# A change to a kernel

A Trainium2 kernel in raw Bass. Each change is traced through the code before it is run; then its result is given, and at the end why.

## The inputs

From the reference program:

~~~python
kernel_name = 'mk_xattn_ffn_d2_seqx_r8_87b434'
~~~

The reference program's inputs, by name, type and shape:

~~~text
x: float32 [32, 64, 512]
ctx_4096: float32 [32, 64, 512]
L0_xattn_Wq: float32 [512, 4096]
L0_xattn_bq: float32 [4096]
L0_xattn_Wkv: float32 [512, 2048]
L0_xattn_bkv: float32 [2048]
L0_xattn_Wo: float32 [4096, 512]
L0_xattn_bo: float32 [512]
L0_ffn_gate_w: float32 [512, 8]
L0_ffn_up_w: float32 [512, 1024]
L0_ffn_down_w: float32 [1024, 512]
L0_ffn_fc1_w: float32 [512, 256]
L0_ffn_fc2_w: float32 [256, 512]
L0_ffn_expert_w: float32 [256, 256]
L0_ffn_ln_gamma: float32 [512]
L0_ffn_ln_beta: float32 [512]
L1_xattn_wq: float32 [512, 512]
L1_xattn_wk: float32 [128, 512]
L1_xattn_wv: float32 [128, 512]
L1_xattn_wo: float32 [512, 512]
L1_xattn_ln_w: float32 [512]
L1_ffn_W_gate: float32 [512, 8]
L1_ffn_b_gate: float32 [8]
L1_ffn_W_e: float32 [8, 512, 512]
L1_ffn_b_e: float32 [8, 512]
~~~

## The kernel

This version passes the check below. Parts that the changes do not touch are left out, as marked.

~~~python
from collections import namedtuple
from contextlib import ExitStack
import concourse.bass as bass
from concourse import mybir
F32 = mybir.dt.float32
F16 = mybir.dt.float16
U32 = mybir.dt.uint32
ACT = mybir.ActivationFunctionType
ALU = mybir.AluOpType
AX = mybir.AxisListType
ds = bass.ds
P = 128
D = 512
KC = D // P
NTOK = 32 * 64
NT = NTOK // P
NC = 4
# ... lines 18 to 30 left out
PS = 64.0
SC0 = UN2 * P ** -0.5
SC1 = UN2 * HD1 ** -0.5
# ... lines 34 to 37 left out
def w(eng, sem, value):
    if not (isinstance(value, int) and value <= 0):
        eng.wait_ge(sem, value)
Place = namedtuple("Place", "qs PT ks qT kT V E PP on onh oT yn b_q b_kv b_tq b_tk b_s b_tp b_pv b_to b_y")
WQ, UP0, UP1, SMALL, DN0, DN1, FC2KV, WO = range(8)
PIECES = (WQ, UP0, UP1, SMALL, DN0, DN1, FC2KV, WO, 8, 9, 12, 13, 10, 11, 14, 15)
def build(nc, x, ctxT, wB, wX, biasB, bo, gam, bet, lnw, be, bg, w_split, out):
    with ExitStack() as stack:
        def sb(name, cols, dt=F16):
            return stack.enter_context(nc.sbuf_tensor(name, [P, cols], dt))[:, :]
        def sem(name):
            return stack.enter_context(nc.semaphore(name))
        banks = [stack.enter_context(nc.psum_tensor(f"bank{i}", [P, 512], F32))[:, :] for i in range(8)]
        banks16 = [b.bitcast(F16) for b in banks]
        X = sb("X", NT * D, F32).rearrange("p (t d) -> p t d", t=NT)
# ... lines 53 to 56 left out
        AW = sb("AW", 10240)
# ... lines 58 to 60 left out
        ident = sb("ident", P)
# ... lines 62 to 68 left out
        smx = sb("smx", 3 * 16, F32)
# ... lines 70 to 95 left out
        PPb = AW[:, 2048:4096].rearrange("p (k s m) -> p k s m", s=2, m=64)
        PTb = AW[:, 4096:6144]
# ... lines 98 to 133 left out
        REST = Place(qs=heads(R4[:, 4096:6144]), PT=R4[:, 4096:6144], ks=kheads(R4[:, 6144:7168]), qT=qturned(R4[:, 7168:9216]),
                     kT=kturned(R4[:, 9216:10240]), V=vhalves(R4[:, 10240:10752]), E=exps(R4[:, 10752:12800].bitcast(F32)),
                     PP=phalves(R2[:, 16384:18432]), on=R4[:, 12800:13312].bitcast(F32), onh=ohalves(R5[:, 0:512]),
                     oT=oturned(R5[:, 512:1024]), yn=yn, b_q=0, b_kv=1, b_tq=(4, 5), b_tk=6, b_s=(0, 1),
                     b_tp=((4, 5), (4, 5)), b_pv=6, b_to=7, b_y=0)
        TILE1 = REST._replace(qT=qturned(R3[:, 3072:4096].bitcast(F16)), kT=kturned(R3[:, 1024:1536].bitcast(F16)),
                              PP=phalves(R3[:, 2048:3072].bitcast(F16)), onh=ohalves(R2[:, 16384:17408].bitcast(F32)),
                              oT=oturned(R2[:, 17408:18432].bitcast(F32)), yn=R3[:, 2560:3072], b_tq=(5, 0), b_tk=1)
        yn2 = R3[:, 1536:2048]
        y_last = R2[:, 15360:16384].bitcast(F32)
        T20 = parts(R1, 0, KC, P)
        TILE0 = Place(qs=heads(R1[:, 1024:3072]), PT=R1[:, 1024:3072], ks=kheads(R1[:, 3072:4096]), qT=qturned(R1[:, 4096:6144]),
                      kT=kturned(R1[:, 6144:7168]), V=vhalves(R1[:, 7168:7680]), E=exps(R3[:, 0:1024]),
# ... lines 147 to 152 stand in the diff
            return REST
        raw_in = [sem("raw_in0"), sem("raw_in1")]
        x_in = [sem(f"x_in{c}") for c in range(NC)]
        const_in, gb_in, out_done = sem("const_in"), sem("gb_in"), sem("out_done")
        be_in = {e: sem(f"be_in{e}") for e in range(0, NE, 2)}
        w_scaled, w_hi, w_lo = sem("w_scaled"), sem("w_hi"), sem("w_lo")
        w0_hi, w0_lo = sem("w0_hi"), sem("w0_lo")
        kv0_in, q0_in, o0_in, ctx0_in, bias_in = (sem(n) for n in ("kv0_in", "q0_in", "o0_in", "ctx0_in", "bias_in"))
        ctx_hi, ctx_lo = sem("ctx_hi"), sem("ctx_lo")
        id_zero, id_ready, bias_ready, bo_added = sem("id_zero"), sem("id_ready"), sem("bias_ready"), sem("bo_added")
        n_bn, n_mv, n_arg, n_ln, n_r0, n_a, n_a2, n_b, n_r = (sem("n_" + s) for s in "bn mv arg ln r0 a a2 b r".split())
        n_xn, n_hi, n_lo, n_turned, n_stored = (sem("n_" + s) for s in "xn hi lo turned stored".split())
# ... lines 165 to 171 stand in the diff
        g_mm, g_top, g_sum = sem("g_mm"), sem("g_top"), sem("g_sum")
        f_mm, f_rt, f_y, f_t, f_g, f_b, f_add = (sem("f_" + s) for s in "mm rt y t g b add".split())
        y_bn, y_mv, y_arg, y_ln, y_r0, y_a, y_a2, y_b, y_r = (sem("y_" + s) for s in "bn mv arg ln r0 a a2 b r".split())
        a_q, a_qhi, a_qlo, a_kv, a_kvhi, a_klo, a_kdup = (sem("a_" + s) for s in "q qhi qlo kv kvhi klo kdup".split())
        q_in, k_in, pr_in = [sem("q_in0"), sem("q_in1")], sem("k_in"), sem("pr_in")
        a_tq, a_tqev, a_tk, a_tkev = (sem("a_" + s) for s in "tq tqev tk tkev".split())
        b_s, b_max, b_sub, b_exp, b_sum, b_rec, b_phi, b_plo = (
            sem("b_" + s) for s in "s max sub exp sum rec phi plo".split())
        b_t, b_tev, b_o, b_on, b_ohi, b_olo = (sem("b_" + s) for s in "t tev o on ohi olo".split())
        a_to, a_toev, a_y, a_add = (sem("a_" + s) for s in "to toev y add".split())
        r_mm, r_lg, r_top, r_idx, r_f, r_m1, r_m2, r_mask = (sem("r_" + s) for s in "mm lg top idx f m1 m2 mask".split())
        e_mm, e_bias, e_rel, e_acc, x_done = (sem(s) for s in "e_mm e_bias e_rel e_acc x_done".split())
        z_ready = sem("z_ready")
        st_out = sem("st_out")
        z0_ready = sem("z0_ready")
        up_in, fc1_in, ex_in, dn_in, fc2_in = (sem(n) for n in ("up_in", "fc1_in", "ex_in", "dn_in", "fc2_in"))
        wq_in, wkv_in, wo_in, g1_in = sem("wq_in"), sem("wkv_in"), sem("wo_in"), sem("g1_in")
        we_in = [sem(f"we_in{e}") for e in range(NE)]
        waits_passed = sem("waits_passed")
# ... lines 191 to 196 left out
        def attn_stat(n):
            return n * 2 + 30 if not isinstance(n, int) or n > 1 else (28, 33)[n]
        def ffn_stat(n):
            return n * 2 + 35 if not isinstance(n, int) or n < NT - 2 else 48 + n
        def attn_turn(n):
            return n * 2 + 31 if not isinstance(n, int) or n > 0 else 28
        def chunk_first(c):
            return c * TC + NT + TC + (1 if c == 2 else 0)
        def tile_root(n):
            return 7 if isinstance(n, int) and n == attn_stat(0) else n - 24
        def chunk_root_of(c):
            return c + 6 if c == 2 else c + 5
        def ffn_turn(n):
            return n * 2 + 34 if not isinstance(n, int) or n < NT - 1 else 63
# ... lines 211 to 215 left out
        def _(sp):
            def x_chunk(c):
                sp.dma_start(X[:, c * TC:(c + 1) * TC, :],
# ... lines 219 to 223 left out
            def kp(k):
                return k[1] if isinstance(k, tuple) else k % 2
# ... lines 226 to 249 left out
            def spare(k, x, conv_before):
                piece(k, wX[ds(x, 1)].rearrange("a p n -> (a p) n") if not isinstance(x, int) else wX[x], conv_before)
            def store(x, conv):
                sp.wait_ge(w_lo, conv + 1)
                dst = w_split[ds(x, 1)].rearrange("a p n -> (a p) n") if not isinstance(x, int) else w_split[x]
# ... lines 255 to 312 left out
            sp.wait_ge(b_s, 4)
# ... lines 314 to 324 left out
            def turn_q(n):
                sp.wait_ge(a_qlo, n + 1)
                sp.wait_ge(b_s, n * 2)
# ... lines 328 to 332 left out
            def turn_p(n, b):
                sp.wait_ge(b_plo, n * 2 + b + 1)
                sp.wait_ge(b_o, n * 2 + b)
                sp.dma_start_transpose(blocks(REST.PT), REST.PP.rearrange("p k s m -> p (k s m)")).then_inc(pr_in, 16)
            def store_out(n):
                sp.wait_ge(x_done, n + 1)
                sp.dma_start(out[n * P:(n + 1) * P, :], X[:, n, :]).then_inc(out_done, 16)
# ... lines 340 to 352 left out
        def _(pool):
            g = nc.gpsimd
            g.memset(ident, 0.0).then_inc(id_zero, 1)
            pool.wait_ge(id_zero, 1)
            g.affine_select(out=ident, in_=ident, compare_op=ALU.not_equal, fill=1.0, base=0,
# ... lines 358 to 360 left out
            def split(conv, src, hi, lo, scale=WS, row_scale=None):
                if row_scale is None:
                    g.tensor_scalar(src, src, scale, 1.0, ALU.mult, ALU.mult).then_inc(w_scaled, 1)
                else:
                    for k in range(KC):
                        last = g.tensor_scalar(src[:, k * D:(k + 1) * D], src[:, k * D:(k + 1) * D],
                                               row_scale[:, k:k + 1], scale, ALU.mult, ALU.mult)
                    last.then_inc(w_scaled, 1)
                alone(pool, w_scaled, conv + 1)
                g.tensor_scalar(hi, src, 1.0, 1.0, ALU.mult, ALU.mult).then_inc(w_hi, 1)
                pool.wait_ge(w_hi, conv + 1)
                rest(src, hi, lo)
            def rest(src, hi, lo):
                for a in range(0, src.shape[1], FINE):
                    q = slice(a, a + FINE)
                    last = g.tensor_tensor(lo[:, q], src[:, q], hi[:, q], ALU.subtract)
# ... lines 377 to 386 left out
            def add_bo(c):
                pool.wait_ge(y_add, (c + 1) * TC)
                for t in range(c * TC, (c + 1) * TC):
                    g.tensor_tensor(X[:, t, :], X[:, t, :], bob, ALU.add).then_inc(bo_added, 1)
# ... lines 391 to 394 left out
            g.tensor_scalar(biases, biases, WS, 1.0, ALU.mult, ALU.mult).then_inc(bias_ready, 1)
# ... lines 396 to 400 left out
            def spare_piece(conv, slot, arrivals, stored, row_scale=None):
                alone(pool, raw_in[slot], arrivals * 16)
                src, hi, lo = raw[:, slot, :], staged[:, 0:2048], staged[:, 2048:4096]
                if row_scale is None:
                    g.tensor_scalar(src, src, WS, 1.0, ALU.mult, ALU.mult).then_inc(w_scaled, 1)
                else:
                    for k in range(KC):
                        last = g.tensor_scalar(src[:, k * D:(k + 1) * D], src[:, k * D:(k + 1) * D],
                                               row_scale[:, k:k + 1], WS, ALU.mult, ALU.mult)
# ... lines 410 to 413 left out
                g.tensor_scalar(hi, src, 1.0, 1.0, ALU.mult, ALU.mult).then_inc(w_hi, 1)
# ... lines 415 to 451 left out
            def add_experts(n):
                for e in range(1, NE):
# ... lines 454 to 456 left out
                    g.tensor_tensor(acc, acc, tmp[:, e % 2, :], ALU.add).then_inc(e_acc, 1)
                pool.wait_ge(e_acc, n * (NE - 1) + NE - 1)
                xt = X[:, ds(n, 1), :].rearrange("p a d -> p (a d)")
                g.tensor_tensor(xt, xt, acc, ALU.add).then_inc(x_done, 1)
# ... lines 461 to 463 left out
        def newton(dve, s, k, n, sem_r0, sem_a, sem_a2, sem_b, sem_r):
            v_, r0, a_, b_, r_ = (s[:, m * k:(m + 1) * k] for m in (0, 2, 3, 4, 5))
            dve.wait_ge(sem_r0, n + 1)
            nc.vector.tensor_tensor(a_, v_, r0, ALU.mult).then_inc(sem_a, 1)
            dve.wait_ge(sem_a, n + 1)
            nc.vector.tensor_tensor(b_, a_, r0, ALU.mult).then_inc(sem_a2, 1)
            dve.wait_ge(sem_a2, n + 1)
            nc.vector.tensor_scalar(a_, b_, -0.5, 1.5, ALU.mult, ALU.add).then_inc(sem_b, 1)
            dve.wait_ge(sem_b, n + 1)
            nc.vector.tensor_tensor(r_, r0, a_, ALU.mult).then_inc(sem_r, 1)
            dve.wait_ge(sem_r, n + 1)
        def root(act, s, k, n, sem_arg, sem_ln, sem_r0):
# ... lines 476 to 478 left out
            nc.scalar.activation(s[:, 2 * k:3 * k], s[:, k:2 * k], ACT.Exp, scale=-0.5).then_inc(sem_r0, 1)
# ... lines 480 to 486 left out
        def chunk_var(dve, c, first=None):
# ... lines 488 to 492 left out
            nc.vector.tensor_scalar(croot[:, 0:TC], cmv[:, :, 1], EPS, None, ALU.add).then_inc(n_arg, 1)
# ... lines 494 to 497 left out
        def chunk_xn(dve, n, t, xt, buf):
            if t >= 2:
                dve.wait_ge(n_lo, n - 1)
            nc.vector.tensor_scalar(buf[:, t % 2, :], xt, cmv[:, t, 0:1], croot[:, 5 * TC + t:5 * TC + t + 1],
                                    ALU.subtract, ALU.mult).then_inc(n_xn, 1)
        def tile_lo(dve, n, par, src, turned=None):
            dve.wait_ge(n_hi, n + 1)
            w(dve, n_turned, n - 1 if turned is None else turned)
            nc.vector.tensor_tensor(xs[:, par, 1, :], src, xs[:, par, 0, :], ALU.subtract).then_inc(n_lo, 1)
        def tile_hi(act, n, par, src, turned=None):
            act.wait_ge(n_xn, n + 1)
            w(act, n_turned, n - 1 if turned is None else turned)
            nc.scalar.activation(xs[:, par, 0, :], src, ACT.Copy).then_inc(n_hi, 1)
        def tile_turn(pe, n, par, bank, stored):
            pe.wait_ge(n_lo, n + 1)
            w(pe, n_stored, stored)
            for sk in range(2 * KC):
                last = pe.transpose(banks16[bank][:, sk * P:(sk + 1) * P],
                                    xs[:, par, sk // KC, (sk % KC) * P:(sk % KC + 1) * P], ident)
            last.then_inc(n_turned, 1)
        def tile_store(act, n, bank, dst):
            act.wait_ge(n_turned, n + 1)
            nc.scalar.activation(dst, banks16[bank][:, 0:2 * KC * P].rearrange("p (a n) -> p a n", a=2 * KC),
                                 ACT.Copy).then_inc(n_stored, 1)
        def norm_stats(dve, n, par, xt, rms=False):
# ... lines 523 to 527 left out
            nc.vector.tensor_scalar(s[:, 8:9], s[:, 7:8], 1.0 + EPS if rms else 1.0, EPS * EPS if rms else EPS,
                                    ALU.mult, ALU.add).then_inc(n_arg, 1)
        def norm_root(act, n, par):
            root(act, stat[:, 16 * par + 8:16 * par + 14], 1, tile_root(n), n_arg, n_ln, n_r0)
        def norm_apply(dve, n, par, xt, buf):
            s = stat[:, 16 * par:16 * par + 16]
            newton(dve, s[:, 8:14], 1, tile_root(n), n_r0, n_a, n_a2, n_b, n_r)
            nc.vector.tensor_scalar(buf, xt, s[:, 6:7], s[:, 13:14], ALU.subtract, ALU.mult).then_inc(n_xn, 1)
        def n_is_first(n):
            return isinstance(n, int) and n == 0
        def has(n, back):
            return not isinstance(n, int) or 0 <= n - back < NT
        def x_tile(n):
            return X[:, n, :] if isinstance(n, int) else X[:, ds(n, 1), :].rearrange("p a d -> p (a d)")
        @block.tensor
        def _(pe):
# ... lines 544 to 556 left out
            def b_proj(s, c, par, j, place=None):
                n = s * 6 + (j if place is None else place)
                w(pe, p_lo, n - 1)
                if isinstance(s, int) and 0 < s < NC and j == 4:
                    pe.wait_ge(ctx_lo, s + 1)
                if j < 5:
                    W_ = WBq[par] if j < 4 else WBkv[par]
                    src = XT if j < 4 else CT
                    cols = slice(j * P, (j + 1) * P) if j < 4 else slice(0, P)
# ... lines 566 to 569 left out
                        last = group3(banks[1][:, t * P:(t + 1) * P],
                                      [(lambda p, k=k: CT[:, c, p, k, t * P:(t + 1) * P],
                                        lambda p, k=k: WBkv[par][:, p, k, P:2 * P]) for k in range(KC)], None)
                    last.then_inc(p_mm, 1)
            def b_scores(s, hf):
                for blk in range(8):
                    b, hp = 4 * hf + blk // 2, blk % 2
                    last = group3(banks[2 + hf][:, blk * 64:(blk + 1) * 64],
# ... lines 578 to 591 stand in the diff
                    pe.wait_ge(o_lo, s * 4 + jb - 1)
                elif not (isinstance(s, int) and s == 0):
                    pe.wait_ge(y_add, s * 4 + jb - 1)
                out_v = banks[6 + jb % 2].rearrange("p (h b l) -> p h b l", h=HG, b=2)
                for bb in range(2):
                    b = 2 * jb + bb
                    for p in range(2):
                        last = pe.matmul(out_v[:, :, bb, :], V[:, b, p, :],
                                         PTb[:, b * 256:(b + 1) * 256], start=(p == 0), stop=(p == 1))
                last.then_inc(o_mm, 1)
            def b_out(s, par, t):
                pe.wait_ge(o_lo, s * 4 + (3 if t == 0 else 4))
                if isinstance(s, int) and s == 0 and t == 0:
# ... lines 605 to 615 left out
            def ffn_job(c, q):
# ... lines 617 to 619 left out
                if isinstance(c, int) and c == 0 and kind != UP:
# ... lines 621 to 631 left out
            def b_step(s, c, par, last, norm=None, split=None):
                def turn(t):
                    if norm is not None:
                        tile_turn(pe, norm + t, t % 2, 2 + t % 2, norm + t - 1)
                pe.wait_ge(p_lo, 6 if isinstance(s, int) and s == 0 else s * 6 + 5)
                b_scores(s, 0)
                b_scores(s, 1)
                early = isinstance(s, int) and s < 2
                def out(t):
                    if not (isinstance(s, int) and s <= 2):
                        b_out(s - 1, par if c > 0 else 1 - par, t)
# ... lines 643 to 650 stand in the diff
                    turn(1)
                    b_pv(s, 2)
                    b_pv(s, 3)
                    b_out(s, par, 0)
                    b_out(s, par, 1)
                    turn(2)
                    turn(3)
                    b_out(s, par, 2)
# ... lines 659 to 661 left out
                def proj(j):
                    b_proj(s + 1, (c + 1) % NC, par if c < NC - 1 else 1 - par, j)
                if split is not None:
                    pe.wait_ge(w_lo, split)
                out(0)
                out(1)
                proj(0)
                out(2)
# ... lines 670 to 677 stand in the diff
                proj(4)
                b_pv(s, 2)
                b_pv(s, 3)
                proj(5)
                if early:
                    for t in range(TC):
                        b_out(s, par, t)
                        if t % 2 == 0:
                            turn(t)
                            turn(t + 1)
# ... lines 688 to 691 left out
            for place, j in enumerate(FIRST):
# ... lines 693 to 712 left out
            def ffn_down(c, t):
                if t >= 2:
                    pe.wait_ge(f_y, c * TC + t - 1)
                tt = slice(t * P, (t + 1) * P)
                if t == 0 and isinstance(c, int):
# ... lines 718 to 723 left out
            def ffn_fc2(t):
                tt = slice(t * P, (t + 1) * P)
                group3(banks[7 if t % 2 == 0 else 3], [(lambda p, k=k: eoT[:, p, k, tt], lambda p, k=k: Wfc2[:, p, k, :])
                                                       for k in range(2)], f_mm)
            def ffn_chunk(c):
# ... lines 729 to 739 left out
                for t in range(TC):
                    if ahead and t == 1:
                        pe.wait_ge(a_qlo, 1)
# ... lines 743 to 747 left out
                    ffn_fc2(t)
                    if ahead and t == 2:
                        pe.wait_ge(n_stored, n + 3)
                        turn_k(0)
                    if t < 2:
                        for u in (2 * t, 2 * t + 1):
                            tile_turn(pe, n + u, u % 2, 4 + u % 2, n + (u - 1))
                pe.wait_ge(n_stored, n + TC)
# ... lines 756 to 761 stand in the diff
            def turn_q(n):
                pe.wait_ge(a_qlo, n + 1)
                pl = home(n)
                for t in range(16):
                    bank, k = pl.b_tq[t // 8], t % 8
                    last = pe.transpose(banks16[bank][:, k * P:(k + 1) * P],
                                        pl.qs[:, 2 * t:2 * t + 2].rearrange("p h s d -> p (h s d)"), ident)
                last.then_inc(a_tq, 1)
            def turn_k(n):
                pe.wait_ge(a_kdup, n + 1)
                for g in range(NG):
                    last = pe.transpose(banks16[home(n).b_tk][:, g * P:(g + 1) * P], home(n).ks[:, g].rearrange("p j s d -> p (j s d)"), ident)
                last.then_inc(a_tk, 1)
            def scores(n, b):
                if b == 0:
                    w(pe, a_add, n)
                    pe.wait_ge(a_kvhi, n + 1)
                    pe.wait_ge(a_klo, n + 1)
                    if n < 2:
                        pe.wait_ge(a_tqev, n + 1)
# ... lines 782 to 796 stand in the diff
            def turn_p(n, b):
                pe.wait_ge(b_plo, n * 2 + b + 1)
                if b == 1:
                    pe.wait_ge(b_tev, n * 2 + 1)
                for blk in range(16):
                    last = pe.transpose(banks16[home(n).b_tp[b][blk // 8]][:, (blk % 8) * P:(blk % 8 + 1) * P],
                                        home(n).PP[:, blk].rearrange("p s m -> p (s m)"), ident)
                last.then_inc(b_t, 1)
            def weigh_v(n, b):
                if n < 2:
                    pe.wait_ge(b_tev, n * 2 + b + 1)
# ... lines 808 to 811 left out
                pl = home(n)
                for blk in range(16):
                    g = blk % NG
                    for p in range(2):
                        last = pe.matmul(banks[pl.b_pv][:, blk * 16:(blk + 1) * 16], pl.PT[:, blk * P:(blk + 1) * P],
                                         pl.V[:, b, p, g * 16:(g + 1) * 16], start=(p == 0), stop=(p == 1))
                last.then_inc(b_o, 1)
            def turn_o(n):
                pe.wait_ge(b_olo, n * 2 + 2)
                for b in range(2):
                    for p in range(2):
                        for q in range(2):
                            k = b * 4 + p * 2 + q
                            last = pe.transpose(banks16[home(n).b_to][:, k * P:(k + 1) * P], home(n).onh[:, b, p, q * P:(q + 1) * P], ident)
# ... lines 826 to 831 stand in the diff
                pe.wait_ge(n_stored, ffn_turn(n) + 1)
                group3(banks[7][:, 0:NE], [(lambda p, k=k: tt[:, p, k, :], lambda p, k=k: Wg1[:, p, k, :])
                                           for k in range(KC)], r_mm)
            def expert(n, e, tt):
                if isinstance(n, int) and n == 0:
                    pe.wait_ge(we_in[e], 16)
                    pe.wait_ge(f_y, NT)
                if not (isinstance(n, int) and n == 0 and e < 2):
# ... lines 840 to 945 left out
        def _(act):
            sc = nc.scalar
# ... lines 948 to 950 left out
            def w0_part(dst, src):
                sc.activation(dst, src, ACT.Copy, scale=WS).then_inc(w0_hi, 1)
# ... lines 953 to 955 left out
            sc.activation(CT[:, 0, 0].rearrange("p k n -> p (k n)"), raw[:, 1, :], ACT.Copy).then_inc(ctx_hi, 1)
            chunk_root(act, 0)
            def bias_col(g, a):
                return biases[:, ds(g + a, 1)] if not isinstance(g, int) else biases[:, g + a:g + a + 1]
            def proj_hi(s, g, j, place=None):
                alone(act, p_mm, s * 6 + (j if place is None else place) + 1)
                if j < 4:
                    sc.activation(qT[:, 0, :, j, :], banks[j % 2].rearrange("p (b l) -> p b l", l=64), ACT.Identity, bias=bias_col(g * HG, j)).then_inc(p_hi, 1)
                elif j == 4:
                    sc.activation(kT[:, 0, :], banks[0], ACT.Identity, bias=bias_col(g, 32)).then_inc(p_hi, 1)
                else:
                    v = banks[1].rearrange("p (t d) -> p t d", t=TC)
                    for odd in range(2):
                        for half in range(2):
                            last = sc.activation(V[64 * half:64 * half + 64, odd:BC:2, 0, :],
                                                 v[64 * odd:64 * odd + 64], ACT.Copy, scale=UN)
                    last.then_inc(p_hi, 1)
            def o_part(s, g, jb):
                alone(act, o_mm, s * 4 + jb + 1)
                sc.activation(oT[:, 0, :, jb * P:(jb + 1) * P], banks[6 + jb % 2].rearrange("p (h n) -> p h n", h=HG), ACT.Identity,
                              bias=bias_col(g, 40)).then_inc(o_hi, 1)
            def b_step(s, g, gn, last, norm=None):
# ... lines 978 to 983 left out
                def turned_x(t):
                    if norm is not None and norm < NT:
                        x_turned(norm + t, t)
                    elif norm is not None:
                        tile_store(act, norm + t, 2 + t % 2, T1[:, :, :, t * P:(t + 1) * P].rearrange("p s k n -> p (s k) n"))
                def exp(hf):
                    act.wait_ge(s_sub, s * 2 + hf + 1)
                    e = Eb[:, 8 * hf:8 * hf + 8, :]
# ... lines 992 to 1009 stand in the diff
                    o_part(s, g, 1)
                    turned_x(0)
                    turned_x(1)
                    o_part(s, g, 2)
                    o_part(s, g, 3)
                    hi(2)
                    hi(3)
                    turned_x(2)
                    turned_x(3)
                    return
                early = isinstance(s, int) and s < NC - 1
                exp(0)
                exp(1)
                if early:
                    proj(0)
                phi(0)
# ... lines 1026 to 1039 stand in the diff
                o_part(s, g, 0)
                o_part(s, g, 1)
                hi(0)
                proj(4)
                hi(1)
                o_part(s, g, 2)
                o_part(s, g, 3)
                proj(5)
# ... lines 1048 to 1053 left out
            def q0_half(h):
                cols = slice(256 * h, 256 * h + 256)
# ... lines 1056 to 1095 left out
            def job(c, q):
                kind, m = JOBS[q]
                act.wait_ge(u_mm, c * 12 + q + 1)
                if kind == UP:
                    sc.activation(rel[:, m % 2, :], banks[q % 2], ACT.Relu, scale=UN).then_inc(u_rel, 1)
                    act.wait_ge(u_sq, c * 8 + m + 1)
                    sc.activation(hT[:, 0, m, :], h32, ACT.Copy).then_inc(u_hi, 1)
                else:
                    dst = (xlT if kind == FC1 else eoT)[:, 0, m, :]
                    sc.activation(dst, banks[q % 2], ACT.Copy, scale=UN).then_inc(u_hi, 1)
# ... lines 1106 to 1141 left out
            def expert(n, e):
# ... lines 1143 to 1147 left out
                sc.activation(dst, tmp[:, e % 2, :], ACT.Relu, scale=msk[:, 16 + e:17 + e]).then_inc(e_rel, 1)
            def project_hi(n):
                pl = home(n)
                act.wait_ge(a_q, n + 1)
                q = banks[pl.b_q].rearrange("p (h d) -> p h d", h=32)
                sc.activation(pl.qs[:, :, 0, :], q, ACT.Copy)
                sc.activation(pl.qs[:, :, 2, :], q, ACT.Copy).then_inc(a_qhi, 1)
                act.wait_ge(a_kv, n + 1)
                k = banks[pl.b_kv][:, 0:P].rearrange("p (g d) -> p g d", g=NG)
                sc.activation(pl.ks[:, :, 0, 0, :], k, ACT.Copy)
                sc.activation(pl.ks[:, :, 0, 1, :], k, ACT.Copy)
                for b in range(2):
                    for half in range(2):
                        last = sc.activation(pl.V[64 * half:64 * half + 64, b, 0, :],
                                             banks[pl.b_kv][64 * b:64 * b + 64, P:2 * P], ACT.Copy, scale=UN)
                last.then_inc(a_kvhi, 1)
            def turned_q(n):
                pl = home(n)
                act.wait_ge(a_tq, n + 1)
                for h in range(2):
                    last = sc.activation(pl.qT[:, :, 8 * h:8 * h + 8, :].rearrange("p b t l -> p t b l"),
                                         banks16[pl.b_tq[h]].rearrange("p (t b l) -> p t b l", t=8, b=2), ACT.Copy)
                last.then_inc(a_tqev, 1)
            def turned_k(n):
                act.wait_ge(a_tk, n + 1)
# ... lines 1173 to 1185 stand in the diff
                    act.wait_ge(b_o, n * 2 + 1)
                for h in range(2):
                    last = sc.activation(home(n).PT[:, h * 1024:(h + 1) * 1024], banks16[home(n).b_tp[b][h]], ACT.Copy)
                last.then_inc(b_tev, 1)
            def out_hi(n, b):
                act.wait_ge(b_on, n * 2 + b + 1)
                sc.activation(home(n).onh[:, b, 0, :], home(n).on, ACT.Copy).then_inc(b_ohi, 1)
            def turned_o(n):
                act.wait_ge(a_to, n + 1)
                for b in range(2):
                    last = sc.activation(home(n).oT[:, :, :, b * 64:(b + 1) * 64],
                                         banks16[home(n).b_to][:, b * 512:(b + 1) * 512].rearrange("p (s u l) -> p s u l", s=4, u=2),
                                         ACT.Copy)
# ... lines 1199 to 1291 left out
        def _(dve):
# ... lines 1293 to 1297 left out
            def w0_rest(n, dst, src, hi):
                dve.wait_ge(w0_hi, n)
                v.scalar_tensor_tensor(out=dst, in0=src, scalar=WS, in1=hi, op0=ALU.mult, op1=ALU.subtract).then_inc(w0_lo, 1)
            w0_rest(1, WBkv[0][:, 1].rearrange("p k n -> p (k n)"), raw_kv0, WBkv[0][:, 0].rearrange("p k n -> p (k n)"))
            dve.wait_ge(ctx_hi, 1)
            v.tensor_tensor(CT[:, 0, 1].rearrange("p k n -> p (k n)"), raw[:, 1, :],
                            CT[:, 0, 0].rearrange("p k n -> p (k n)"), ALU.subtract).then_inc(ctx_lo, 1)
            def q0_rest(h):
                cols = slice(256 * h, 256 * h + 256)
# ... lines 1307 to 1320 left out
            def bias_col(g, a):
                return biases[:, ds(g + a, 1)] if not isinstance(g, int) else biases[:, g + a:g + a + 1]
            def lo(dst, src, bias, hi, done):
                v.scalar_tensor_tensor(out=dst, in0=src, scalar=bias, in1=hi, op0=ALU.add, op1=ALU.subtract).then_inc(done, 1)
            def proj_lo(s, g, j, place=None):
# ... lines 1326 to 1328 left out
                elif j == 4:
                    lo(kT[:, 1, :], banks[0], bias_col(g, 32), kT[:, 0, :], p_lo)
                else:
                    vv = banks[1].rearrange("p (t d) -> p t d", t=TC)
                    for odd in range(2):
                        h = slice(64 * odd, 64 * odd + 64)
                        last = v.scalar_tensor_tensor(out=V[0:64, odd:BC:2, 1, :], in0=vv[h], scalar=UN,
                                                      in1=V[h, odd:BC:2, 0, :], op0=ALU.mult, op1=ALU.subtract)
                    last.then_inc(p_lo, 1)
            def b_step(s, c, g, gn, last, norm=None, first_again=False):
                first = None if norm is None else norm % NT
                def stats():
                    if isinstance(s, int) and s == NG * NC - 2:
                        chunk_stats(dve, NC, x_tile)
                    elif norm is not None:
# ... lines 1344 to 1355 left out
                def blocks(hf):
                    return slice(8 * hf, 8 * hf + 8)
                def wide(cols):
                    return cols.unsqueeze(2).to_broadcast([P, 8, 64])
                def shift(hf):
                    n = s * 2 + hf + 1
                    S = banks[2 + hf].rearrange("p (k m) -> p k m", m=64)
                    dve.wait_ge(s_mm, n)
                    v.tensor_reduce(smx[:, blocks(hf)], S, AX.X, ALU.max).then_inc(s_max, 1)
                    dve.wait_ge(s_max, n)
                    v.tensor_tensor(Eb[:, blocks(hf), :], S, wide(smx[:, blocks(hf)]), ALU.subtract).then_inc(s_sub, 1)
                def prob(hf):
                    n = s * 2 + hf + 1
                    sums, recs = smx[:, 16 + 8 * hf:24 + 8 * hf], smx[:, 32 + 8 * hf:40 + 8 * hf]
                    dve.wait_ge(s_exp, n)
                    v.tensor_reduce(sums, Eb[:, blocks(hf), :], AX.X, ALU.add).then_inc(s_sum, 1)
# ... lines 1372 to 1374 left out
                    v.scalar_tensor_tensor(out=Eb[:, blocks(hf), :], in0=Eb[:, blocks(hf), :], scalar=PS,
                                           in1=wide(recs), op0=ALU.mult, op1=ALU.mult).then_inc(s_prob, 1)
                def plo(hf):
                    dve.wait_ge(s_phi, s * 2 + hf + 1)
                    v.tensor_tensor(PPb[:, blocks(hf), 1, :], Eb[:, blocks(hf), :], PPb[:, blocks(hf), 0, :],
                                    ALU.subtract).then_inc(s_plo, 1)
                def olo(jb):
                    dve.wait_ge(o_hi, s * 4 + jb + 1)
                    cols = slice(jb * P, (jb + 1) * P)
                    lo(oT[:, 1, :, cols], banks[6 + jb % 2].rearrange("p (h n) -> p h n", h=HG), bias_col(g, 40),
                       oT[:, 0, :, cols], o_lo)
                def add(s, c, t):
                    dve.wait_ge(y_mm, s * 4 + t + 1)
                    if t == 0 and not isinstance(s, int) and not first_again:
                        dve.wait_ge(bo_added, (c + 1) * TC)
                    xt = x_tile(c * TC + t)
                    v.scalar_tensor_tensor(out=xt, in0=banks[6 + t % 2], scalar=UN2, in1=xt,
                                           op0=ALU.mult, op1=ALU.add).then_inc(y_add, 1)
                if last:
                    shift(0)
                    add(s - 1, c - 1, 0)
                    shift(1)
                    prob(0)
                    add(s - 1, c - 1, 1)
# ... lines 1399 to 1401 left out
                    add(s - 1, c - 1, 2)
                    add(s - 1, c - 1, 3)
# ... lines 1404 to 1415 left out
                    add(s, c, 0)
                    xlo(2)
                    xlo(3)
                    for t in range(1, TC):
                        add(s, c, t)
                    return
                early = isinstance(s, int) and s < 2
                def add_last(t):
                    if not (isinstance(s, int) and s <= 2):
                        add(s - 1, (c - 1) % NC, t)
# ... lines 1426 to 1428 left out
                if isinstance(s, int) and s < NC - 1:
# ... lines 1430 to 1436 left out
                if not (isinstance(s, int) and s < NC - 1):
# ... lines 1438 to 1440 left out
                if isinstance(s, int) and s < NC - 1:
                    proj(1)
                    dve.wait_ge(ctx_hi, s + 2)
                    v.tensor_tensor(CT[:, s + 1, 1].rearrange("p k n -> p (k n)"), raw[:, s % 2, :],
                                    CT[:, s + 1, 0].rearrange("p k n -> p (k n)"), ALU.subtract).then_inc(ctx_lo, 1)
                stats()
                if not (isinstance(s, int) and s < NC - 1):
# ... lines 1448 to 1462 left out
                if early:
                    xnorm(2)
                    add(s, c, 0)
                    xlo(2)
                    add(s, c, 1)
                    xnorm(3)
                    xlo(3)
                    add(s, c, 2)
                    add(s, c, 3)
# ... lines 1472 to 1501 left out
            def y_tile(n):
                return y_last if isinstance(n, int) and n == NT - 1 else yn
            def y_stats(n):
# ... lines 1505 to 1509 left out
                v.tensor_scalar(ystat[:, 8:9], ystat[:, 7:8], EPS, None, ALU.add).then_inc(y_arg, 1)
            def y_norm(n):
                newton(dve, ystat[:, 8:14], 1, n, y_r0, y_a, y_a2, y_b, y_r)
                y = y_tile(n)
                v.tensor_scalar(y, y, ystat[:, 6:7], ystat[:, 13:14], ALU.subtract, ALU.mult).then_inc(f_t, 1)
                dve.wait_ge(f_t, n + 1)
                v.tensor_tensor(y, y, gamb, ALU.mult).then_inc(f_g, 1)
            def y_add_to_x(n):
                y = y_tile(n)
                dve.wait_ge(f_g, n + 1)
                v.tensor_tensor(y, y, betb, ALU.add).then_inc(f_b, 1)
                dve.wait_ge(f_b, n + 1)
                v.tensor_tensor(x_tile(n), x_tile(n), y, ALU.add).then_inc(f_add, 1)
            def job(c, q):
# ... lines 1524 to 1526 left out
                if kind == UP:
                    dve.wait_ge(u_rel, c * 8 + m + 1)
                    w(dve, u_lo, c * 12 + q)
                    v.tensor_tensor(h32, rel[:, m % 2, :], rel[:, m % 2, :], ALU.mult).then_inc(u_sq, 1)
                    dve.wait_ge(u_hi, c * 12 + q + 1)
                    v.tensor_tensor(hT[:, 1, m, :], h32, hT[:, 0, m, :], ALU.subtract).then_inc(u_lo, 1)
                else:
                    dst = xlT if kind == FC1 else eoT
                    dve.wait_ge(u_hi, c * 12 + q + 1)
                    v.scalar_tensor_tensor(out=dst[:, 1, m, :], in0=banks[q % 2], scalar=UN,
                                           in1=dst[:, 0, m, :], op0=ALU.mult, op1=ALU.subtract).then_inc(u_lo, 1)
            def gate_sums(c):
# ... lines 1539 to 1543 left out
                for t in range(TC):
                    mm = v.tensor_scalar(rsum[:, t:t + 1], m8[:, t * NE:t * NE + 1],
                                         m8[:, t * NE + 1:t * NE + 2], UN2, ALU.add, ALU.mult)
                mm.then_inc(g_sum, 1)
            def y_of(c, t):
# ... lines 1549 to 1554 left out
                v.tensor_scalar(part, banks[bf], rsum[:, t:t + 1], None, ALU.mult).then_inc(f_rt, 1)
                dve.wait_ge(f_rt, n + 1)
                v.scalar_tensor_tensor(out=y_tile(n), in0=banks[bd], scalar=UN, in1=part, op0=ALU.mult, op1=ALU.add).then_inc(f_y, 1)
# ... lines 1558 to 1601 left out
            def mask_of(n):
                dve.wait_ge(r_mm, n + 1)
                v.scalar_tensor_tensor(out=lgt, in0=banks[7][:, 0:NE], scalar=UN, in1=bgb,
                                       op0=ALU.mult, op1=ALU.add).then_inc(r_lg, 1)
# ... lines 1606 to 1612 left out
                v.tensor_scalar(msk[:, 0:8], iota8, idxf[:, 0:1], 0.5, ALU.is_equal, ALU.mult).then_inc(r_m1, 1)
                v.tensor_scalar(msk[:, 8:16], iota8, idxf[:, 1:2], 0.5, ALU.is_equal, ALU.mult).then_inc(r_m2, 1)
# ... lines 1615 to 1617 left out
                v.tensor_tensor(msk[:, 16:24], msk[:, 0:8], msk[:, 8:16], ALU.add).then_inc(r_mask, 1)
            def expert(n, e):
                if isinstance(n, int) and n == 0 and e in (0, 2, 4):
# ... lines 1621 to 1626 left out
                elif e > 2:
# ... lines 1628 to 1630 left out
                v.scalar_tensor_tensor(out=tmp[:, e % 2, :], in0=banks[2 + e % 2], scalar=UN, in1=beb[:, e, :],
                                       op0=ALU.mult, op1=ALU.add).then_inc(e_bias, 1)
            def q_lo(n):
                pl = home(n)
                dve.wait_ge(a_qhi, n + 1)
                v.tensor_tensor(pl.qs[:, :, 1, :], banks[pl.b_q].rearrange("p (h d) -> p h d", h=32), pl.qs[:, :, 0, :],
                                ALU.subtract).then_inc(a_qlo, 1)
            def kv_lo(n):
                pl = home(n)
                ks, V = pl.ks, pl.V
                dve.wait_ge(a_kvhi, n + 1)
                v.tensor_tensor(ks[:, :, 0, 2, :], banks[pl.b_kv][:, 0:P].rearrange("p (g d) -> p g d", g=NG),
                                ks[:, :, 0, 0, :], ALU.subtract)
                for b in range(2):
                    h = slice(64 * b, 64 * b + 64)
                    last = v.scalar_tensor_tensor(out=V[0:64, b, 1, :], in0=banks[pl.b_kv][h, P:2 * P], scalar=UN,
                                                  in1=V[h, b, 0, :], op0=ALU.mult, op1=ALU.subtract)
                last.then_inc(a_klo, 1)
                alone(dve, a_klo, n + 1)
                v.tensor_copy(ks[:, :, 1, 0:3, :], ks[:, :, 0, 0:3, :]).then_inc(a_kdup, 1)
# ... lines 1651 to 1677 stand in the diff
                dve.wait_ge(b_rec, n * 2 + b + 1)
                v.tensor_tensor(pl.on.rearrange("p (k d) -> p k d", d=16), banks[pl.b_pv][:, 0:256].rearrange("p (k d) -> p k d", d=16),
                                wide(smx[:, 32:48], 16), ALU.mult).then_inc(b_on, 1)
            def out_lo(n, b):
                pl = home(n)
                dve.wait_ge(b_ohi, n * 2 + b + 1)
                v.tensor_tensor(pl.onh[:, b, 1, :], pl.on, pl.onh[:, b, 0, :], ALU.subtract).then_inc(b_olo, 1)
            def add_out(n):
                dve.wait_ge(a_y, n + 1)
                xt = x_tile(n)
                v.scalar_tensor_tensor(out=xt, in0=banks[home(n).b_y], scalar=UN2, in1=xt, op0=ALU.mult, op1=ALU.add).then_inc(a_add, 1)
# ... lines 1689 to 1855 left out
~~~

## The check

Each version is built for the chip and then run in the instruction-level simulator with its race detector on. The run must end, and the outputs must be finite and agree with the reference within bounds. A version can fail by a data race, a semaphore race, a deadlock, NaN or inf, wrong values, a read of memory that it has not written, or a refusal by the build. The simulator fills memory that was never written with NaN and refuses most reads of bytes that still belong to an earlier tile. The race detector takes semaphore waits and drains, with what follows from them, as order. Queue order serves between TensorE's matmuls and transposes, except in the row-tile case below; on another engine it does not order a compute instruction's write after an earlier compute instruction's read, whatever the distance. It also counts as data races, when nothing orders them, two engines on one PSUM bank and 32-partition quadrant, reads included; two matmuls from different row tiles of one tiling mode into one bank and quadrant; and two Pool instructions in which different Q7 cores both read or both write the same 16 partitions, the cores being counted from each operand's start partition. A wait on an engine's compute instruction covers its earlier compute instructions. Most reads of SBUF or PSUM bytes last written under another tensor's name are refused, padding included.

## Change 1, to the kernel above

~~~diff
--- before.py
+++ after.py
@@ -147,6 +147,14 @@
                       PP=phalves(R3[:, 1024:2048].bitcast(F16)), on=R1[:, 7680:8192].bitcast(F32),
                       onh=ohalves(R3[:, 2048:2560]), oT=oturned(R3[:, 0:512]), yn=R1[:, 7168:8192].bitcast(F32),
                       b_q=2, b_kv=3, b_tq=(0, 1), b_tk=4, b_s=(2, 3), b_tp=((6, 7), (6, 7)), b_pv=4, b_to=5, b_y=4)
+        def early(n):
+            return isinstance(n, int) and n < 2
+        def s_banks(n, b):
+            return home(n).b_s if early(n) or b == 0 else (4, 5)
+        def s_parts(n, b):
+            if early(n):
+                return [home(n).E[:, 8 * h:8 * h + 8, :] for h in range(2)]
+            return [banks[i].rearrange("p (k m) -> p k m", m=64) for i in s_banks(n, b)]
         def home(n):
             if isinstance(n, int) and n < 2:
                 return (TILE0, TILE1)[n]
@@ -165,7 +173,7 @@
         p_mm, p_hi, p_lo = sem("p_mm"), sem("p_hi"), sem("p_lo")
         s_mm, s_max, s_sub, s_exp, s_sum, s_rec, s_prob, s_phi, s_plo = (
             sem("s_" + s) for s in "mm max sub exp sum rec prob phi plo".split())
-        t_mm, t_ev = sem("t_mm"), sem("t_ev")
+        t_in = [sem("t_in0"), sem("t_in1")]
         o_mm, o_hi, o_lo = sem("o_mm"), sem("o_hi"), sem("o_lo")
         y_mm, y_add = sem("y_mm"), sem("y_add")
         u_mm, u_rel, u_sq, u_hi, u_lo = (sem("u_" + s) for s in "mm rel sq hi lo".split())
@@ -578,14 +586,8 @@
                                   [(lambda p: qT[:, p, b, 2 * hp:2 * hp + 2, :].rearrange("p h l -> p (h l)"),
                                     lambda p: kT[:, p, b * 64:(b + 1) * 64])], None)
                 last.then_inc(s_mm, 1)
-            def b_turn(s, hf):
-                pe.wait_ge(s_plo, s * 2 + hf + 1)
-                for blk in range(8):
-                    last = pe.transpose(banks16[4 + hf][:, blk * P:(blk + 1) * P],
-                                        PPb[:, 8 * hf + blk].rearrange("p s m -> p (s m)"), ident)
-                last.then_inc(t_mm, 1)
             def b_pv(s, jb):
-                pe.wait_ge(t_ev, s * 2 + jb // 2 + 1)
+                pe.wait_ge(t_in[jb // 2], (s + 1) * 16)
                 if jb == 0:
                     pe.wait_ge(p_lo, s * 6 + 6)
                 if jb >= 2:
@@ -643,8 +645,6 @@
                 if last:
                     for t in range(TC):
                         out(t)
-                    b_turn(s, 0)
-                    b_turn(s, 1)
                     b_pv(s, 0)
                     b_pv(s, 1)
                     turn(0)
@@ -670,8 +670,6 @@
                 out(3)
                 proj(1)
                 proj(2)
-                b_turn(s, 0)
-                b_turn(s, 1)
                 proj(3)
                 b_pv(s, 0)
                 b_pv(s, 1)
@@ -756,6 +754,8 @@
             def project(n, ctx_t, tt):
                 pl = home(n)
                 pe.wait_ge(n_stored, attn_turn(n) + 1)
+                if n >= 3:
+                    pe.wait_ge(b_plo, n * 2 - 1)
                 group3(banks[pl.b_q], [(lambda p, k=k: tt[:, p, k, :], lambda p, k=k: Wq1[:, p, k, :]) for k in range(KC)], a_q)
                 group3(banks[pl.b_kv][:, 0:256], [(lambda p, k=k: ctx_t(p, k), lambda p, k=k: Wkv1[:, p, k, :])
                                                   for k in range(KC)], a_kv)
@@ -782,15 +782,18 @@
                         pe.wait_ge(a_tkev, n + 1)
                     else:
                         pe.wait_ge(k_in, (n - 1) * 16)
+                elif n < 2:
+                    pe.wait_ge(b_sub, n * 2 + 1)
                 else:
-                    pe.wait_ge(b_sub, n * 2 + 1)
+                    pe.wait_ge(b_plo, n * 2)
+                    pe.wait_ge(b_tev, 4)
                 if n >= 2:
                     pe.wait_ge(q_in[b], (n - 1) * 16)
                 pl = home(n)
                 for blk in range(16):
                     j, g = blk % 2, blk // 2
                     rows = slice(64 * j, 64 * j + 48)
-                    last = pe.matmul(banks[pl.b_s[j]][:, g * 64:(g + 1) * 64],
+                    last = pe.matmul(banks[s_banks(n, b)[j]][:, g * 64:(g + 1) * 64],
                                      pl.qT[rows, b, 2 * g:2 * g + 2, :].rearrange("p t l -> p (t l)"),
                                      pl.kT[rows, g, b * 64:(b + 1) * 64], start=True, stop=True)
                 last.then_inc(b_s, 1)
@@ -826,6 +829,8 @@
                 last.then_inc(a_to, 1)
             def output(n):
                 pe.wait_ge(a_toev, n + 1)
+                if 2 <= n < NT - 1:
+                    pe.wait_ge(a_qlo, n + 2)
                 group3(banks[home(n).b_y], [(lambda p, qu=qu: home(n).oT[:, 2 * p + qu // 2, qu % 2, :], lambda p, qu=qu: Wo1[:, p, qu, :])
                                   for qu in range(4)], a_y)
             def gate(n, tt):
@@ -992,18 +997,21 @@
                     sc.activation(e, e, ACT.Exp, scale=SC0).then_inc(s_exp, 1)
                 def phi(hf):
                     act.wait_ge(s_prob, s * 2 + hf + 1)
+                    w(act, t_in[hf], s * 16)
                     sc.activation(PPb[:, 8 * hf:8 * hf + 8, 0, :], Eb[:, 8 * hf:8 * hf + 8, :], ACT.Copy).then_inc(s_phi, 1)
-                def turned(hf):
-                    act.wait_ge(t_mm, s * 2 + hf + 1)
-                    sc.activation(PTb[:, hf * 1024:(hf + 1) * 1024], banks16[4 + hf], ACT.Copy).then_inc(t_ev, 1)
+                def turn(hf):
+                    act.wait_ge(s_plo, s * 2 + hf + 1)
+                    w(act, o_mm, s * 4 - 2 + 2 * hf)
+                    act.dma_start_transpose(PTb[:, hf * 1024:(hf + 1) * 1024].rearrange("p (k n) -> p k n", n=P),
+                                            PPb[:, 8 * hf:8 * hf + 8].rearrange("p k s m -> p (k s m)")).then_inc(t_in[hf], 16)
                 if last:
                     chunk_root(act, norm // TC)
                     exp(0)
                     exp(1)
                     phi(0)
                     phi(1)
-                    turned(0)
-                    turned(1)
+                    turn(0)
+                    turn(1)
                     hi(0)
                     hi(1)
                     o_part(s, g, 0)
@@ -1026,14 +1034,16 @@
                 phi(1)
                 if early:
                     proj(1)
+                    turn(0)
+                    turn(1)
                     act.wait_ge(raw_in[s % 2], (32, 16, 48)[s])
                     sc.activation(CT[:, s + 1, 0].rearrange("p k n -> p (k n)"), raw[:, s % 2, :], ACT.Copy).then_inc(ctx_hi, 1)
                 else:
                     proj(0)
+                    turn(0)
+                    turn(1)
                     proj(1)
                 proj(2)
-                turned(0)
-                turned(1)
                 if norm is not None:
                     chunk_root(act, norm // TC)
                 proj(3)
@@ -1173,13 +1183,16 @@
                 sc.activation(home(n).kT, banks16[home(n).b_tk].rearrange("p (t n) -> p t n", t=8), ACT.Copy).then_inc(a_tkev, 1)
             def exponentials(n, b):
                 m = n * 2 + b + 1
-                E = home(n).E
                 act.wait_ge(b_sub, m)
-                sc.activation(E, E, ACT.Exp, scale=SC1).then_inc(b_exp, 1)
+                for S in s_parts(n, b):
+                    last = sc.activation(S, S, ACT.Exp, scale=SC1)
+                last.then_inc(b_exp, 1)
                 act.wait_ge(b_exp, m)
                 if n >= 2:
                     w(act, pr_in, (m - 5) * 16)
-                sc.activation(home(n).PP[:, :, 0, :], E, ACT.Copy, scale=PS).then_inc(b_phi, 1)
+                for h, S in enumerate(s_parts(n, b)):
+                    last = sc.activation(home(n).PP[:, 8 * h:8 * h + 8, 0, :], S, ACT.Copy, scale=PS)
+                last.then_inc(b_phi, 1)
             def turned_p(n, b):
                 act.wait_ge(b_t, n * 2 + b + 1)
                 if b == 1:
@@ -1651,27 +1664,31 @@
             def wide(cols, k):
                 return cols.unsqueeze(2).to_broadcast([P, cols.shape[1], k])
             def less_max(n, b):
-                pl = home(n)
                 dve.wait_ge(b_s, n * 2 + b + 1)
+                S = [banks[i].rearrange("p (k m) -> p k m", m=64) for i in s_banks(n, b)]
                 for h in range(2):
-                    last = v.tensor_reduce(smx[:, 8 * h:8 * h + 8], banks[pl.b_s[h]].rearrange("p (k m) -> p k m", m=64), AX.X, ALU.max)
+                    last = v.tensor_reduce(smx[:, 8 * h:8 * h + 8], S[h], AX.X, ALU.max)
                 last.then_inc(b_max, 1)
                 dve.wait_ge(b_max, n * 2 + b + 1)
-                for h in range(2):
-                    last = v.tensor_tensor(pl.E[:, 8 * h:8 * h + 8, :], banks[pl.b_s[h]].rearrange("p (k m) -> p k m", m=64),
-                                           wide(smx[:, 8 * h:8 * h + 8], 64), ALU.subtract)
+                for h, E in enumerate(s_parts(n, b)):
+                    last = v.tensor_tensor(E, S[h], wide(smx[:, 8 * h:8 * h + 8], 64), ALU.subtract)
                 last.then_inc(b_sub, 1)
             def row_sums(n, b):
-                dve.wait_ge(b_exp, n * 2 + b + 1)
-                v.tensor_reduce(smx[:, 16:32], home(n).E, AX.X, ALU.add).then_inc(b_sum, 1)
+                dve.wait_ge(b_exp if early(n) else b_phi, n * 2 + b + 1)
+                for h, E in enumerate(s_parts(n, b)):
+                    last = v.tensor_reduce(smx[:, 16 + 8 * h:24 + 8 * h], E, AX.X, ALU.add)
+                last.then_inc(b_sum, 1)
             def reciprocals(n, b):
                 dve.wait_ge(b_sum, n * 2 + b + 1)
                 v.reciprocal(smx[:, 32:48], smx[:, 16:32]).then_inc(b_rec, 1)
             def probs_lo(n, b):
                 PP = home(n).PP
                 dve.wait_ge(b_phi, n * 2 + b + 1)
-                v.scalar_tensor_tensor(out=PP[:, :, 1, :], in0=home(n).E, scalar=PS, in1=PP[:, :, 0, :],
-                                       op0=ALU.mult, op1=ALU.subtract).then_inc(b_plo, 1)
+                for h, E in enumerate(s_parts(n, b)):
+                    k = slice(8 * h, 8 * h + 8)
+                    last = v.scalar_tensor_tensor(out=PP[:, k, 1, :], in0=E, scalar=PS, in1=PP[:, k, 0, :],
+                                                  op0=ALU.mult, op1=ALU.subtract)
+                last.then_inc(b_plo, 1)
             def out_scale(n, b):
                 pl = home(n)
                 dve.wait_ge(b_o, n * 2 + b + 1)
~~~

### Trace

1. The hunks in order.
- Helpers: `early`, `s_banks`, `s_parts`. For n >= 2, scores of b=1 move to banks (4,5), and the exponentials live in PSUM in place of `E`.
- Semaphores: `t_mm`, `t_ev` go, and `t_in[0..1]` come (DMA, 16 each).
- PE `b_turn` is removed. `b_pv` waits `t_in[jb // 2] >= (s+1)*16`.
- `project`: for n >= 3, waits `b_plo >= 2n-1`.
- `scores`, b=1, n >= 2: `b_plo >= 2n` and `b_tev >= 4` replace `b_sub`.
- `output`, 2 <= n < 15: waits `a_qlo >= n+2`.
- ACT `phi` waits `t_in[hf] >= 16s`. `turn(hf)` is a DMA transpose PPb -> PTb on ACT's queue, moved earlier in normal steps.
- `exponentials`, `less_max`, `row_sums`, `probs_lo`: two halves over `s_parts`.

2. Is the transpose legal and of the right shape? The source `PPb[:, 8*hf:8*hf+8]` is 8*2*64 = 1024 fp16 columns. The destination is [128, 8, 128] in SBUF. The Trainium skill (DMA page) requires HWDGE, a 2-byte type, an SBUF destination and a partition count that is a multiple of 16. ACT is HWDGE, and the half offset of 2048 bytes keeps alignment. Block blk lands at columns 128*blk, where the PE plus `turned` put it. The SP version `turn_p` has the same form. Closed.

3. PPb, both directions. The DMA of step s reads after `s_plo >= 2s+hf+1`. DVE reached that after `s_phi`, so both hi and lo are written. Step s+1 `phi(hf)` waits `t_in[hf] >= 16(s+1)`, and `plo` waits that `s_phi`. At s=0 the wait is skipped and no DMA has yet read. Closed.

4. PTb. `turn(hf)` waits `o_mm >= 4s-2+2hf`. At s=1 the values are 2 and 4: `b_pv(0,0..1)` done, then `b_pv(0,2..3)` done, exactly the readers of each half. At s=0 the values are -2 and 0, so there is no wait. At s=5 they are 18 and 20, as needed. `b_pv` waits the full 16 of its half, with no partial count.

5. Can two increments meet one `t_in` wait? The next DMA on `t_in[hf]` is issued only after `phi` has waited the previous total and after `o_mm` shows PE passed its own wait. The two halves have separate semaphores. No semaphore race.

6. Two transpose streams? SP turns begin with tile 2, whose `scores` and `project` come after the b_step phase. The last ACT transpose was waited by `b_pv`, hence by the later X values. The SP turns are ordered after its full count.

7. Does removing `b_turn` lose order on PE? It held `s_plo`, protecting banks 2,3 before `tile_turn(..., 2 + t % 2, ...)`. Those turns follow `b_pv`, whose `t_in` implies `s_plo` and thus `s_sub`. In the non-last branch the projections use banks 0 and 1 with `p_lo`. Closed.

8. Deadlock through ACT's order? ACT now waits `s_plo` 2s+2 before `proj(1)` in a late step, and before the `ctx_hi` copy in an early one. If DVE did `plo(1)` after `proj(1)` (late) or after `dve.wait_ge(ctx_hi, s + 2)` (early), the two would wait for each other. The old order needed `plo(1)` only before DVE's `proj(3)`. The DVE calls are in left-out lines 1426 to 1440 and 1448 to 1462, so the deciding order is unseen. The seven left-out early lines before `proj(1)` have room for both `plo` calls. In the `last` branch ACT's turn calls sit where `turned` sat, and PE already needed `s_plo` there. This stays the largest open risk.

9. Second phase, n=2 then a middle n=7. `scores(7,0)` writes banks 0,1 after `a_add >= 7`: tile 6's attention is entirely finished. `scores(7,1)` writes 4,5 after `b_plo >= 14`, which is `probs_lo(6,1)`, the last reader there; ACT's reads come earlier through `b_phi`. For n=2, `b_plo >= 4` and `b_tev >= 4` cover TILE1's turned P in banks 4,5. Since `a_add >= n` already implies tile n-1's attention is done, these waits cannot block. The row tiles at 0 and 64 write separate banks.

10. `project(n+1)` reuses banks 0,1 while tile n's b=0 exponentials sit there. The wait `b_plo >= 2n+1` is `probs_lo(n,0)`: for n+1=3, value 5. For n+1=2, tile 1 has E in SBUF and needs nothing new. Could this wait cycle? In the old code one REST `E` served both b, so DVE had to run `probs_lo(n,0)` before `less_max(n,1)`, which overwrites E. The old `project(n+1)` had to follow the read of S(n,1) in banks 0,1. So `probs_lo(n,0)` precedes `q_lo(n+1)` and does not depend on it. Closed.

11. `output(n)` waits `a_qlo >= n+2`; is `project(n+1)` earlier on PE? The loop is left out. `project` prints no `a_add` wait although bank 0 is also `b_y`, while `scores(n,0)` prints `w(pe, a_add, n)`. That fits projection before the preceding output; the other order would leave bank 0 unprotected against `add_out`. The last is n=14, value 16, which `project(15)` supplies. n=15 is exempt; its `a_toev` follows `b_olo`, after all reads of bank 0. The printed lines favour no cycle.

12. Does `row_sums` waiting `b_phi` cycle with `w(act, pr_in, (m-5)*16)`? For (2,1), m=6: one P transpose must be done, which needs `b_plo >= 5`, that is `probs_lo(2,0)`. Step 10 puts this before `less_max(2,1)`, so before `row_sums(2,1)`. No cycle.

13. PSUM collisions between ACT and DVE. Order in the new code for one b: DVE max; wait `b_max`; subtract in place; `b_sub`; ACT exp in place; wait `b_exp`; ACT phi; `b_phi`; DVE sums; DVE lo. The two engines never touch the bank together, which the PSUM page requires even for reads. Early tiles keep E in SBUF and may overlap reads on `b_exp`. All writes are fp32 and each DVE instruction has one PSUM input.

14. Halved instructions. The increment is on the second half, and a wait covers earlier ones. smx columns 16:24 and 24:32 both precede `b_sum`. smx 0:16 is rewritten only after the subtract, through `b_sub`, `b_exp` and `b_phi`. PP slices 8h:8h+8 match E shape [P, 8, 64]. Every operand is written before it is read.

15. Other users of banks 4,5 after tile 2? The `ffn_chunk` turns use 4,5 but finish before. Experts use 2,3 (`banks[2 + e % 2]`), the gate uses 7, `b_pv` 6 and `b_to` 7. The bank of the main loop's x turns is in left-out lines, so it is not decided here.

16. Weighing. No fault follows from the printed lines. The unseen risks are DVE's `plo` place (step 8) and the bank of the x turns (step 15). The riskiest new access is the ACT-queue transpose into PTb, closed by `w(act, o_mm, s * 4 - 2 + 2 * hf)` and the `t_in` wait in `b_pv`. The in-place PSUM exponentials close on `b_phi`. A pass is expected; deadlock is the nearest alternative.

Verdict before the run: it passes the check (chance of passing: 77 in 100).

### Result

The version passed the check. It also gave the right result on a Trainium2 chip.

## Why change 1 passed

A near version failed with a data race:

~~~text
PsumBankConflict: PSUM bank conflict (core 0): DVE READ(bank0) and the earlier Activation READ(bank0) both use PSUM bank 0, partitions 0-31, and nothing orders them: the earlier instruction is Activation instruction #900 and engine DVE is only synchronized with Activation instructions through #899.
Prior Instruction I-17261 : ACT Activation wait:S[b_exp]>=5 out=[dt.float16@R2_set+16384:[[21504, 128], [128, 8], [1, 64]]] in=[dt.float32@bank0_set:[[512, 128], [1, 512]], 0, 64, 0] func=ActivationFunctionType.Copy 
[cut]
~~~

From that version to this one:

~~~diff
--- before.py
+++ after.py
@@ -1675,5 +1675,5 @@
                 last.then_inc(b_sub, 1)
             def row_sums(n, b):
-                dve.wait_ge(b_exp, n * 2 + b + 1)
+                dve.wait_ge(b_exp if early(n) else b_phi, n * 2 + b + 1)
                 for h, E in enumerate(s_parts(n, b)):
                     last = v.tensor_reduce(smx[:, 16 + 8 * h:24 + 8 * h], E, AX.X, ALU.add)
~~~

The weak place is the exponentials of tiles n >= 2, which `s_parts` moves from SBUF into PSUM banks. ACT then reads a bank twice, in `ACT.Exp` (counted by `b_exp`) and in the `ACT.Copy` into `PP` (counted by `b_phi`), while DVE sums the same bank. `dve.wait_ge(b_exp if early(n) else b_phi, n * 2 + b + 1)` holds DVE until the second read is over; `probs_lo` also waits `b_phi`. For n < 2, `E` is in SBUF, so overlapping reads under `b_exp` are harmless.

The near version waited for `b_exp` on every tile. Its message names an ACT Copy with `wait:S[b_exp]>=5` reading `bank0_set`: n * 2 + b + 1 = 5 gives n = 2, b = 0, the first tile outside `early`. DVE was synchronized only through ACT #899, so the Copy, #900, was unordered with a DVE read of bank 0, very likely the first half of `row_sums`. The message gives the checker's rule. The PSUM skill page states it too for bank and quadrant, reads against reads included, with a hardware error and mostly wrong data for colliding readers.

The version with the `b_phi` wait passed the simulator and gave the right result on a chip. The near version on a chip: not run.

The trace in hindsight. Step 13 decided it: it lists `b_phi; DVE sums; DVE lo`, says the page forbids even two reads, and sets early tiles apart because their `E` is in SBUF. Step 8 left the place of DVE's `plo` calls open and step 15 the bank of the x turns; both rest on left-out lines. The pass shows that neither deadlock nor a conflict arose there. Step 11 inferred the PE order of `project(n+1)` and `output(n)`, and step 10 the old order of `project`, without the loop; the pass rules out a deadlock from those waits. Step 6 argued the order of the two transpose streams loosely, without printed waits linking the two; the simulator pass alone does not settle that for the chip.

To carry over. When a buffer read by both ACT and DVE moves from SBUF to PSUM, check every pair of reads as well as writes: a wait on the producer no longer suffices if the other engine reads the bank again afterwards.
